# A change to a kernel

A Trainium2 kernel in Tile for eight cores. Each change is traced through the code before it is run; then its result is given, and at the end why.

## The inputs

From the reference program:

~~~python
kernel_name = 'mk_seq_preln_d2_jaxref_r8_5f078e'
~~~

The reference program's inputs, by name, type and shape, before any split over the cores:

~~~text
L0_attn_x: bfloat16 [4, 1024, 128]
L0_attn_Wq: bfloat16 [1024, 128]
L0_attn_Wk: bfloat16 [1024, 128]
L0_attn_Wv: bfloat16 [1024, 128]
L0_attn_Wo: bfloat16 [128, 1024]
L0_ffn_gate_w: bfloat16 [8, 128]
L0_ffn_gate_b: bfloat16 [8]
L0_ffn_expert_bias: bfloat16 [8]
L0_ffn_w1: bfloat16 [8, 128, 512]
L0_ffn_b1: bfloat16 [8, 512]
L0_ffn_w2: bfloat16 [8, 512, 128]
L0_ffn_b2: bfloat16 [8, 128]
L1_attn_wq: bfloat16 [128, 128]
L1_attn_w_down: bfloat16 [128, 64]
L1_attn_wk_up: bfloat16 [64, 128]
L1_attn_wv_up: bfloat16 [64, 128]
L1_attn_wo: bfloat16 [128, 128]
L1_ffn_gate_w: bfloat16 [8, 128]
L1_ffn_w1: bfloat16 [8, 128, 352]
L1_ffn_w2: bfloat16 [8, 352, 128]
L1_ffn_w3: bfloat16 [8, 128, 352]
L1_ffn_sw1: bfloat16 [128, 192]
L1_ffn_sw2: bfloat16 [192, 128]
L1_ffn_sw3: bfloat16 [128, 192]
~~~

## The kernel

This version passes the check below. Parts that the changes do not touch are left out, as marked.

~~~python
import math
import ml_dtypes
import numpy as np
import concourse.bass as bass
from concourse import mybir
from concourse.libnrt import (
    PhysicalAddress,
    get_dma_mask_from_physical,
    logical_to_physical_core_id,
)
BF = mybir.dt.bfloat16
F32 = mybir.dt.float32
ACTF = mybir.ActivationFunctionType
ALU = mybir.AluOpType
POOL = mybir.EngineType.Pool
ORDERED = {mybir.EngineType.PE, mybir.EngineType.DVE, mybir.EngineType.Activation, POOL}
P = 128
NBLK = 8
SB = 64
H0 = 16
DH0 = 64
CLAMP = 50.0
NE = 8
# ... lines 24 to 27 left out
EPS = 1e-5
NP = 4
def input_shard_spec():
    return {"L0_attn_x": (("core_a", "core_b"), None, None)}
# ... lines 32 to 40 left out
    row = np.arange(P) % 8
# ... lines 42 to 53 left out
def _route(arm, dst_rank):
    base = arm.logical - arm.logical % 8
    phys = logical_to_physical_core_id(base + dst_rank, arm.node_id_4 & 1, trn_type="TRN2")
    pa = PhysicalAddress.from_phys(phys)
    return pa, get_dma_mask_from_physical(arm.pa.phys, phys)
def _rows(j):
    a = [(2 * j + 1, 0, SB)] + [(kb, 0, P) for kb in range(2 * j, -1, -1)]
    n = {0: 2, 1: 4, 2: 3, 3: 4}[j]
    rows = [a[:n]] + ([a[n:]] if a[n:] else [])
    out = []
    for r in rows:
        o, row = 0, []
        for kb, _, w in r:
            row.append((kb, o, w))
            o += w
        out.append((row, o))
    return out
class Tl:
    def __init__(self, key, make):
        self.key, self.make, self.t = key, make, None
        self.writer, self.readers, self.users, self.ready = None, [], [], 0.0
    def __getitem__(self, idx):
        return self.t[idx]
class Op:
    def __init__(self, i, engs, fn, reads, writes, label):
        self.i, self.engs, self.fn, self.reads, self.writes, self.label = i, engs, fn, reads, writes, label
        self.deps, self.succ, self.news = {}, [], []
        self.prio, self.start, self.end, self.eng = 0.0, None, None, None
        self.tail, self.extra = 0.0, {}
class Planner:
    CROSS, SAME = 0.22, 0.08
    def __init__(self, caps):
        self.ops, self.caps, self.held, self.group = [], caps, [], ""
    def op(self, engs, reads, writes, fn, after=(), tail=0.0, floor=0.0, label=""):
        o = Op(len(self.ops), engs, fn, reads, writes, label)
        o.tail, o.floor, o.boost = tail, floor, self.group
        for t in reads:
            o.floor = max(o.floor, t.ready)
            for w in t.writer or ():
                o.deps[w.i] = 0
        for t in writes:
            o.floor = max(o.floor, t.ready)
            if t.writer is None:
                t.writer = []
                o.news.append(t)
            for w in t.writer:
                o.deps[w.i] = 0
            for w in t.readers:
                if w is not o:
                    o.deps[w.i] = 0
        for a, lat in after:
            o.deps[a.i] = lat
        for t in writes:
            if t.readers:
                t.readers = []
            t.writer = t.writer + [o] if len(t.writer) < 64 else t.writer + [o]
        for t in reads:
            t.readers.append(o)
        for t in set(reads) | set(writes):
            t.users.append(o)
        self.ops.append(o)
        return o
    def plan(self, weight, boosts):
        ops = self.ops
# ... lines 118 to 130 left out
        free = {e: 0.0 for e in ("PE", "ACT", "DVE", "GP")}
# ... lines 132 to 137 left out
        order = []
# ... lines 139 to 152 left out
        while avail:
# ... lines 154 to 174 left out
            avail.remove(o)
            o.start, o.eng, o.end = t, e, t + o.engs[e]
            free[e] = o.end
            for n in o.news:
                if n.key in slots:
                    slots[n.key].remove(min(slots[n.key]))
                    uses[id(n)] = len(n.users)
# ... lines 182 to 192 left out
        order.sort(key=lambda o: (o.start, o.i))
        return order
def kernel(tc, ins, outs):
    nc = tc.nc
    PE, DVE, ACT, GP, SP = nc.tensor, nc.vector, nc.scalar, nc.gpsimd, nc.sync
# ... lines 198 to 205 left out
    pid = SP.partition_id()
    par = pid % 2
    oth = 1 - par
    pidg = GP.partition_id()
    pair = pidg // 2
    peer = 1 - pidg % 2
    CAPS = {"S": 2, "m": 3, "po": 1, "pt": 9, "qz": 4, "th": 3, "at": 4, "w": 4, "aT": 4, "x1": 3, "xb": 4, "xT": 8,
            "h0": 3, "qr": 4, "rt1": 2, "rt2": 2, "x3": 4, "tg": 3, "t2g": 3, "g1": 12, "acc": 4}
    with (
        tc.sbuf_pool(name="wp", bufs=1) as wp,
        tc.sbuf_pool(name="wk", bufs=2) as wk,
        tc.psum_pool(name="ps", bufs=1) as psp,
    ):
        pl = Planner(CAPS)
        uid = [0]
        def nm(s):
            uid[0] += 1
            return f"{s}{uid[0]}"
        def keep(shape, dt, s):
            return wp.tile(shape, dt, name=s)
        def perm(shape, dt, s, ready=0.0):
            t = Tl(None, None)
            t.t = keep(shape, dt, s)
            t.writer, t.ready = [], ready
            return t
        def tmp(tag, shape, dt):
            pool = psp if tag in ("S", "m", "po") else wk
            n = nm(tag)
            return Tl(tag, lambda: pool.tile(shape, dt, name=n, tag=tag, bufs=CAPS[tag]))
        def small(w, dt=F32):
            n = nm("st")
            tag = f"st{w}" + ("b" if dt is BF else "")
            return Tl(None, lambda: wk.tile([P, w], dt, name=n, tag=tag, bufs=12))
        def op(engs, reads, writes, fn, **k):
            return pl.op(engs, reads, writes, fn, **k)
        mm_t = lambda k, n: k * max(0.032, n * 0.00052)
        dve_t = lambda n: 0.07 + 0.00104 * n
        act_t = lambda n: 0.06 + 0.000833 * n
        def pe(reads, writes, fn, t, **k):
            return op({"PE": t}, reads, writes, fn, **k)
        def dve(reads, writes, fn, n, k=1, **kw):
            return op({"DVE": k * 0.07 + 0.00104 * n}, reads, writes, fn, **kw)
        def gp(reads, writes, fn, t, **k):
            return op({"GP": t}, reads, writes, fn, **k)
        def evac(reads, writes, dst, src, n, act=True, **k):
            o = op({"DVE": dve_t(n), "ACT": act_t(n)} if act else {"DVE": dve_t(n)}, reads, writes, None, **k)
            o.fn = lambda: (ACT.copy if o.eng == "ACT" else DVE.tensor_copy)(dst(), src())
            return o
# ... lines 254 to 259 left out
        idt = perm([P, P], BF, "idt", T0 - 2)
        ACT.dma_start(out=idt[:], in_=d_id[:, :])
        wnat = {}
        for k, n in enumerate(("Wk", "Wq", "Wv")):
            t = tmp("w", [P, 8, P], BF)
            t.t, t.writer, t.ready = t.make(), [], T0 - 1 + k
            pl.held.append(t)
            ACT.dma_start(out=t[:], in_=ins["L0_attn_" + n][:, :].rearrange("(p c) d -> p c d", c=8))
            wnat[n] = t
        msk = perm([P, 2, 2 * SB], BF, "msk", T0 + 8)
        SP.dma_start(out=msk[:].rearrange("p a b -> p (a b)"), in_=d_m[bass.ds(par, 1)].rearrange("r p f -> (r p) f"))
# ... lines 271 to 273 left out
        SP.dma_start(out=won[:].rearrange("p a b -> p (a b)"), in_=ins["L0_attn_Wo"][:, :])
# ... lines 275 to 281 left out
        LATE = T0 + 15
# ... lines 283 to 288 left out
        V1 = [perm([P, 2, H0, DH0 + 1], BF, f"V1_{j}") for j in range(NP)]
        V3 = [perm([P, 2, H0, 9], BF, f"V3_{j}") for j in range(NP)]
        latB = [perm([P, 2, 2, SB], BF, f"lat{j}") for j in range(NP)]
        gath = [keep([P, 4, 2, 2, P], BF, f"ga{k}") for k in range(2)]
        fins = [perm([P, 2, P], BF, f"fin{k}") for k in range(2)]
        finp = [Tl(None, None) for _ in range(NP)]
        for t in finp:
            t.writer = []
# ... lines 297 to 305 left out
        gmt = perm([P, 16], BF, "gmt", LATE)
# ... lines 307 to 310 left out
        sw3 = perm([P, 256], BF, "sw3", LATE)
        sw2 = perm([P, 2, P], BF, "sw2", LATE)
        cmat = [perm([P, P], BF, f"cm{k}") for k in range(2)]
        GP.memset(neghalf[:], -0.5)
        GP.memset(grow[:], 0.0)
        GP.memset(ones2[:], 0.0)
        GP.memset(ones2[32:64], 1.0)
        for t in mkts + cmat:
# ... lines 319 to 331 left out
            DVE.memset(t[:, :, :, DH0 : DH0 + 1], 1.0)
        for t in V3:
            DVE.memset(t[:, :, :, 8:9], 1.0)
        for t in gath:
            DVE.memset(t[:], 0.0)
        SP.dma_start(out=gnat[0:8], in_=ins["L0_ffn_gate_w"][:, :])
        SP.dma_start(out=gnat[8:16], in_=ins["L1_ffn_gate_w"][:, :])
        SP.dma_start(out=grow[32:33, :], in_=ins["L0_ffn_gate_b"][:].unsqueeze(0))
        SP.dma_start(out=grow[33:34, :], in_=ins["L0_ffn_expert_bias"][:].unsqueeze(0))
        SP.dma_start(out=b2n[:], in_=ins["L0_ffn_b2"][:, :])
        SP.dma_start(out=b1n[:], in_=ins["L0_ffn_b1"][:, :].rearrange("e (c p) -> (e c) p", p=P))
        SP.dma_start(out=w1[:], in_=ins["L0_ffn_w1"][:, :, :].rearrange("e d f -> d e f"))
        SP.dma_start(out=w2[:], in_=ins["L0_ffn_w2"][:, :, :].rearrange("e (c p) d -> p e c d", p=P))
        SP.dma_start(out=wq1[:, 0], in_=ins["L1_attn_wq"][:, :])
        SP.dma_start(out=wdn[:, 0:64], in_=ins["L1_attn_w_down"][:, :])
        SP.dma_start(out=wku[0:64, 0], in_=ins["L1_attn_wk_up"][:, :])
        SP.dma_start(out=wvu[0:64], in_=ins["L1_attn_wv_up"][:, :])
        SP.dma_start(out=wo1[:], in_=ins["L1_attn_wo"][:, :])
# ... lines 350 to 353 left out
        SP.dma_start(out=gmt[:], in_=d_gm[:, :])
        SP.dma_start(out=fw1[:, :, 0:FF1], in_=ins["L1_ffn_w1"][:, :, :].rearrange("e d f -> d e f"))
        SP.dma_start(out=fw3[:, :, 0:FF1], in_=ins["L1_ffn_w3"][:, :, :].rearrange("e d f -> d e f"))
        for c in range(2):
            SP.dma_start(out=fw2[:, :, c], in_=ins["L1_ffn_w2"][:, 128 * c : 128 * c + 128, :].rearrange("e f d -> f e d"))
        SP.dma_start(out=fw2[0:96, :, 2], in_=ins["L1_ffn_w2"][:, 256:352, :].rearrange("e f d -> f e d"))
        SP.dma_start(out=sw1[:, 0:SH1], in_=ins["L1_ffn_sw1"][:, :])
        SP.dma_start(out=sw3[:, 0:SH1], in_=ins["L1_ffn_sw3"][:, :])
        SP.dma_start(out=sw2[:, 0], in_=ins["L1_ffn_sw2"][0:128, :])
        SP.dma_start(out=sw2[0:64, 1], in_=ins["L1_ffn_sw2"][128:192, :])
        def layernorm(rd, src, n, dst_t, dst):
            mv, rs, ve = small(2 * n), small(n), small(n)
            s6 = [small(6) for _ in range(n)]
            def stats():
                for i in range(n):
                    DVE.bn_stats(s6[i][:], src(i))
                for i in range(n):
                    DVE.bn_aggr(mv[:, 2 * i : 2 * i + 2], s6[i][:])
                DVE.tensor_scalar(ve[:], mv[:].rearrange("p (a b) -> p a b", b=2)[:, :, 1], EPS, None, ALU.add)
            dve(rd, s6 + [mv, ve], stats, 128 * n, 2 * n + 4)
            gp([ve, neghalf], [rs], lambda: GP.tensor_tensor(rs[:], ve[:], neghalf[:, 0:n], ALU.pow), 0.5)
            def norm():
                for i in range(n):
                    DVE.tensor_scalar(dst(i), src(i), mv[:, 2 * i : 2 * i + 1], rs[:, i : i + 1], ALU.subtract, ALU.mult)
            dve(rd + [mv, rs], [dst_t], norm, 128 * n, 2 * n)
        def transposes(rd, srcs, dst_t, dst, act=True, view=lambda t: t):
            n = len(srcs)
            pt = tmp("m", [P, n * P], BF)
            def run():
                for i, s in enumerate(srcs):
                    PE.transpose(pt[:, P * i : P * i + P], s(), idt[:])
            pe(rd + [idt], [pt], run, mm_t(n, P))
            evac([pt], [dst_t], dst, lambda: view(pt[:]), n * P * 0.55, act)
        xn = [perm([P, 2, P], BF, f"xn{j}") for j in range(NP)]
        xnT = [perm([P, 2, P], BF, f"xnT{j}") for j in range(NP)]
        wT = {n: perm([P, 1024], BF, f"T_{n}") for n in ("Wq", "Wk", "Wv")}
        woT = perm([P, 8, P], BF, "woT")
        qT = [[perm([P, 4, P], BF, f"qT{j}_{f}") for f in range(2)] for j in range(NP)]
        kT = [[perm([P, 2, 2, P], BF, f"kT{j}_{f}") for f in range(4)] for j in range(NP)]
        gT = perm([P, 16], BF, "gT")
        nb1 = perm([P, 32], F32, "nb1")
        b1H = perm([P, NE, 4, NE], BF, "b1H")
        k1T = [perm([P, 2, 2, SB], BF, f"k1T{j}") for j in range(NP)]
        q1z = [[tmp("qz", [P, 8, P], BF) for f in range(2)] for j in range(NP)]
        snd = [perm([64, P], BF, f"snd{j}") for j in range(NP)]
        ats, at1s, x2s, rcv = {}, {}, {}, {}
        chainops = {}
        def ln_x(j):
            xs = (lambda i: xk[0][:, i]) if j == 0 else (lambda i: xk[1][:, 2 * j - 2 + i])
            layernorm([xk[j > 0]], xs, 2, xn[j], lambda i: xn[j][:, i])
            transposes(
                [xn[j]], [(lambda i=i: xn[j][:, i]) for i in range(2)], xnT[j],
                lambda: xnT[j][:].rearrange("p a b -> p (a b)"),
            )
        def w_trans(n):
            transposes(
                [wnat[n]], [(lambda c=c: wnat[n][:, c]) for c in range(8)], wT[n],
                lambda: wT[n][:].rearrange("p (a c) -> p c a", c=8), view=lambda t: t.rearrange("p (c a) -> p c a", c=8),
            )
        def k_proj(j, c2):
            pk = tmp("m", [P, 2, 2 * P], F32)
            def run():
                for k in range(2):
                    c = 2 * c2 + k
                    PE.matmul(
                        pk[:, k], wT["Wk"][:, P * c : P * c + P], xnT[j][:].rearrange("p a b -> p (a b)"), start=True, stop=True
                    )
            pe([wT["Wk"], xnT[j]], [pk], run, mm_t(2, 256))
            evac([pk], [kT[j][c2]], lambda: kT[j][c2][:].rearrange("p c a b -> p c (a b)"), lambda: pk[:], 512)
        def q_proj(j, c4):
            pq = tmp("m", [P, 4, P], F32)
            def run():
                for k in range(4):
                    c = 4 * c4 + k
                    PE.matmul(pq[:, k], wT["Wq"][:, P * c : P * c + P], xnT[j][:, :, 0:SB], start=True, stop=True)
            pe([wT["Wq"], xnT[j]], [pq], run, mm_t(4, 128))
            evac([pq], [qT[j][c4]], lambda: qT[j][c4][:], lambda: pq[:], 512)
        def v_proj(j, k, fh):
            pv = tmp("m", [P, 512], F32)
            pe(
                [wT["Wv"], xnT[j]], [pv],
                lambda: PE.matmul(pv[:], xnT[j][:, k], wT["Wv"][:, 512 * fh : 512 * fh + 512], start=True, stop=True),
                mm_t(1, 512),
            )
            evac(
                [pv], [V1[j]], lambda: V1[j][:, k, 8 * fh : 8 * fh + 8, 0:DH0],
                lambda: pv[:].rearrange("p (h d) -> p h d", d=DH0), 512,
            )
        def projs(j):
            for f in range(2):
                q_proj(j, f)
                k_proj(j, 2 * f)
                for k in range(2):
                    v_proj(j, k, f)
                k_proj(j, 2 * f + 1)
        last = {}
        def pv_mms(j, pts, a, rhs_of, o):
            rows = _rows(j)
            lst = [(ri, kb, off, w) for ri in reversed(range(len(rows))) for kb, off, w in reversed(rows[ri][0])]
            for n, (ri, kb, off, w) in enumerate(lst):
                c0 = SB + off - (P - w)
                PE.matmul(o, pts[ri][:, a, c0 : c0 + P], rhs_of(kb), start=(n == 0), stop=(n == len(lst) - 1))
        def row(j, ri, rd, mm, layer):
            row_, tot = _rows(j)[ri]
            ps = tmp("S", [P, 2, 512], F32)
            pt = tmp("pt", [P, 2, 576], BF)
            def run():
                ps.t = ps.t or ps.make()
                for kb, off, w in row_:
                    for a in range(2):
                        mm(ps[:, a, off : off + w], a, kb, P - w)
            prev = [(last[("S", layer)], 0)] if ("S", layer) in last else []
            last[("S", layer)] = pe(rd, [ps], run, (0.12 if layer == 0 else 0.0) + mm_t(len(row_) * (1 + layer), P), after=prev, label="S")
            if ri == 0:
                gp([], [pt], lambda: GP.memset(pt[:, :, 0:SB], 0.0), 0.14, after=[(last[("S", layer)], 0)])
            act_prev = [(last[("A", layer)], 0)] if ("A", layer) in last else []
            if layer == 0:
                th = tmp("th", [P, 2, 512], F32)
                last[("A", 0)] = op(
                    {"ACT": act_t(2 * tot)}, [ps], [th],
                    lambda: ACT.activation(th[:, :, 0:tot], ps[:, :, 0:tot], ACTF.Tanh, scale=DH0 ** -0.5 / CLAMP),
                    after=act_prev, label=f"tanh{j}",
                )
                op(
                    {"ACT": 0.04 + act_t(2 * tot)}, [th], [pt],
                    lambda: ACT.activation(pt[:, :, SB : SB + tot], th[:, :, 0:tot], ACTF.Exp, scale=CLAMP), label=f"exp{j}",
                )
            else:
                last[("A", 1)] = op(
                    {"ACT": act_t(2 * tot)}, [ps], [pt],
                    lambda: ACT.activation(pt[:, :, SB : SB + tot], ps[:, :, 0:tot], ACTF.Exp, scale=8.0 ** -0.5),
                    after=act_prev, label=f"exp1{j}",
                )
            if ri == 0:
                gp(
                    [msk], [pt],
                    lambda: GP.tensor_tensor(
                        pt[:, :, SB : 3 * SB], pt[:, :, SB : 3 * SB],
                        msk[:, layer : layer + 1, :].to_broadcast([P, 2, 2 * SB]), ALU.mult,
                    ), 0.63,
                )
            return pt
        def attn0(j):
# ... lines 497 to 500 left out
            for c in range(8):
                def mm(o, a, kb, q0, c=c):
                    PE.matmul(
                        o, kT[kb // 2][c // 2][64 * a : 64 * a + 64, c % 2, kb % 2],
                        qT[j][c // 4][64 * a : 64 * a + 64, c % 4, q0:P], start=True, stop=True, tile_position=(64 * a, 0),
                    )
                rd = [kT[i][c // 2] for i in range(j + 1)] + [qT[j][c // 4]]
                pts = [row(j, ri, rd, mm, 0) for ri in range(len(_rows(j)))]
                po = tmp("po", [P, 2, DH0 + 1], F32)
                def pv(c=c, pts=pts, po=po):
                    for a in range(2):
                        pv_mms(j, pts, a, lambda kb: V1[kb // 2][:, kb % 2, 2 * c + a], po[:, a])
                pe(pts + vs, [po], pv, mm_t(2 * nkb, 65), label=f"pv{j}")
                rl = small(2)
                a_ = at[c // 4]
                def ev(po=po, rl=rl, a_=a_, c=c):
                    DVE.reciprocal(rl[:], po[:, :, DH0 : DH0 + 1].rearrange("p a b -> p (a b)"))
                    DVE.tensor_tensor(
                        a_[:, P * (c % 4) : P * (c % 4) + P].rearrange("p (a d) -> p a d", a=2),
                        po[:, :, 0:DH0], rl[:].unsqueeze(2).to_broadcast([P, 2, DH0]), ALU.mult,
                    )
                dve([po], [rl, a_], ev, 130, 2.5)
        def attn1(j):
# ... lines 524 to 526 left out
            for g in range(4):
                res = []
                for u in range(2):
                    def mm(o, a, kb, q0, u=u, g=g):
                        h = 4 * g + 2 * u + a
                        PE.matmul(
                            o, k1T[kb // 2][:, kb % 2].rearrange("p a b -> p (a b)"), q1z[j][h // 8][:, h % 8, q0:P],
                            start=True, stop=True,
                        )
                    rd = [k1T[i] for i in range(j + 1)] + [q1z[j][g // 2]]
                    res.append([row(j, ri, rd, mm, 1) for ri in range(len(_rows(j)))])
                po = tmp("po", [P, 4, 9], F32)
                def pv(g=g, res=res, po=po):
                    for i in range(4):
                        h = 4 * g + i
                        pv_mms(j, res[i // 2], i % 2, lambda kb: V3[kb // 2][:, kb % 2, h], po[:, i])
                pe(sum(res, []) + [V3[i] for i in range(j + 1)], [po], pv, mm_t(4 * nkb, 9), label=f"pw{j}")
                rl = small(4)
                def ev(g=g, po=po, rl=rl):
                    DVE.reciprocal(rl[:], po[:, :, 8:9].rearrange("p a b -> p (a b)"))
                    DVE.tensor_tensor(
                        at[:, 32 * g : 32 * g + 32].rearrange("p (i d) -> p i d", d=8), po[:, :, 0:8],
                        rl[:].unsqueeze(2).to_broadcast([P, 4, 8]), ALU.mult,
                    )
                dve([po], [rl, at], ev, 36, 2.5)
        def ln_T(src):
            xb, xT = tmp("xb", [P, P], BF), tmp("xT", [P, P], BF)
            layernorm([src], lambda i: src[:], 1, xb, lambda i: xb[:])
            transposes([xb], [lambda: xb[:]], xT, lambda: xT[:])
            return xT
        def proj0(j):
# ... lines 558 to 563 left out
            pp = tmp("m", [P, P], F32)
            def run():
                for c in range(8):
                    PE.matmul(pp[:], aT[c // 4][:, c % 4], woT[:, c], start=(c == 0), stop=(c == 7))
# ... lines 568 to 570 left out
            return x1
        def ffn0(j, x1):
            xT = ln_T(x1)
            pg = tmp("m", [P, 8], F32)
            def gate():
                PE.matmul(pg[:], xT[:], gT[:, 0:8], start=True, stop=False)
                PE.matmul(pg[:], ones2[:], grow[:], start=False, stop=True)
            pe([xT, gT, ones2, grow], [pg], gate, 0.1)
            mx, mk, mb = small(8), small(8), small(8, BF)
            def top():
                DVE.max(mx[:], pg[:])
                DVE.tensor_scalar(mk[:], pg[:], mx[:, 0:1], None, ALU.is_ge)
                DVE.tensor_scalar(mb[:], pg[:], mx[:, 0:1], None, ALU.is_ge)
# ... lines 584 to 588 left out
            py = tmp("m", [P, P], F32)
            def bias():
                for k in range(2):
                    PE.matmul(py[:], mkt[:], cmat[k][:], start=(k == 0), stop=(k == 1))
# ... lines 593 to 596 left out
            for e in range(NE):
                ph = tmp("m", [P, 4, P], F32)
                h = tmp("h0", [P, 4, P], BF)
                def first(e=e, ph=ph):
                    for c in range(4):
                        PE.matmul(ph[:, c], w1[:, e, P * c : P * c + P], xT[:], start=True, stop=True)
# ... lines 603 to 610 left out
                def second(e=e, h=h, ye=ye):
                    for c in range(4):
                        PE.matmul(ye[:], h[:, c], w2[:, e, c], start=(c == 0), stop=(c == 3))
# ... lines 614 to 620 left out
            return x2
        def rope_apply(rd, dst_t, dst, pa, pb, cs, sn, n, dshape):
            t1, t2 = tmp("rt1", [P, 256], F32), tmp("rt2", [P, 256], F32)
            def run():
                DVE.tensor_tensor(dshape(t1[:, 0:n]), pa(), cs(), ALU.mult)
                DVE.tensor_tensor(dshape(t2[:, 0:n]), pb(), sn(), ALU.mult)
            dve(rd + [rope], [t1, t2], run, 2 * n, 2)
            gp([t1, t2], [dst_t], lambda: GP.tensor_tensor(dst(), t1[:, 0:n], t2[:, 0:n], ALU.add), 0.1 + 0.0023 * n)
        groups = [list(range(8))]
        def l1_local(j):
# ... lines 631 to 641 left out
            def send():
                box["cm"] = tc.collective(replica_groups=groups, shared_outs=[ev[0:64]], sems=1, stream=f"x{j}")
                box["cc"] = box["cm"].__enter__()
                box["cc"].remote_dma_broadcast_einops(
                    ev[0:64], snd[j][:], remote_sem=box["cc"].sems[0], repeat="R p f -> S p R f"
                )
            def recv():
                box["cc"].wait_inc(box["cc"].sems[0], 16, acquire=[ev[0:64]])
                box["cm"].__exit__(None, None, None)
            pre = [(last["x"], 0)] if "x" in last else []
# ... lines 652 to 662 left out
            def qmm():
                for k in range(2):
                    PE.matmul(pq[:, k], wq1[:, k], xT[:], start=True, stop=True)
            pe([wq1, xT], [pq], qmm, mm_t(2, P))
            qr = tmp("qr", [P, P], BF)
            sp = lambda t: t.rearrange("p (b i) -> p b i", b=2)
            rope_apply(
                [pq], qr, lambda: qr[:], lambda: sp(pq[:, 0]), lambda: sp(pq[:, 1]),
# ... lines 671 to 682 left out
            def kmm():
                for k in range(2):
                    PE.matmul(pk[:, k], wku[:, k], lt[:].rearrange("p b r i -> p (b r i)"), start=True, stop=True)
# ... lines 686 to 692 left out
            def vmm():
                for b in range(2):
                    PE.matmul(pv[:, b], lt[:, b].rearrange("p r i -> p (r i)"), wvu[:], start=True, stop=True)
# ... lines 696 to 699 left out
        def ffn1(j):
# ... lines 701 to 713 left out
            def g1():
                DVE.tensor_copy(lg[:], pg[:])
                DVE.max(mx[:], lg[:])
                DVE.tensor_scalar(ngm[:], mx[:, 0:1], -1.0, None, ALU.mult)
# ... lines 718 to 722 left out
            def g2():
                DVE.reciprocal(rs[:], sm[:])
                DVE.scalar_tensor_tensor(tk[:], lg[:], mx[:, 1:2], ex[:], ALU.is_ge, ALU.mult)
                DVE.tensor_scalar(comb[:], tk[:], rs[:], 1.0 if tail else 0.5, ALU.mult, ALU.mult)
            dve([sm, lg, mx, ex], [rs, tk, comb], g2, 24, 6)
            acc = tmp("acc", [P, P], F32)
            fin = lambda: fins[j // 2][:, j % 2]
            units = {}
            skey = "f1t" if tail else "f1"
            nn = lambda e: 2 if e == NE else 3
            def emit(us):
                ph = tmp("m", [P, 2, 2, P], F32)
                def run():
                    for s in range(2):
                        for k, (e, c) in enumerate(us):
                            f = slice(P * c, P * c + P)
                            w = (sw1, sw3)[s][:, f] if e == NE else (fw1, fw3)[s][:, e, f]
                            PE.matmul(ph[:, s, k], w, xT[:], start=True, stop=True)
                pe([xT, fw1, fw3, sw1, sw3], [ph], run, mm_t(4, P), after=[(o, 0) for o in last.get(skey, [])[-2:-1]])
                t2, g = tmp("t2g", [P, 2, P], F32), tmp("g1", [P, 2, P], BF)
                if tail:
                    op({"ACT": act_t(256)}, [ph], [t2], lambda: ACT.activation(t2[:], ph[:, 0], ACTF.Silu), after=[(gexp, 0)])
                else:
                    th = tmp("tg", [P, 2, P], F32)
                    op({"ACT": act_t(256)}, [ph], [th], lambda: ACT.activation(th[:], ph[:, 0], ACTF.Tanh, scale=0.5))
                    dve(
                        [th, ph], [t2],
                        lambda: DVE.scalar_tensor_tensor(t2[:], th[:], 1.0, ph[:, 0], ALU.add, ALU.mult), 256,
                    )
                dve([t2, ph], [g], lambda: DVE.tensor_tensor(g[:], t2[:], ph[:, 1], ALU.mult), 256)
                for k, u in enumerate(us):
                    units[u] = (g, k)
            def out_of(e):
                sh = e == NE
                us = [units[(e, c)] for c in range(nn(e))]
                py = tmp("m", [P, P], F32)
                def run():
                    for c, (g, k) in enumerate(us):
                        PE.matmul(
                            py[:], g[:, k], sw2[:, c] if sh else fw2[:, e, c], start=(c == 0), stop=(c == nn(e) - 1)
                        )
                prev[0] = pe([g for g, _ in us] + [fw2, sw2], [py], run, mm_t(nn(e), P), after=[(prev[0], 0)])
                last.setdefault(skey, []).append(prev[0])
                dst = finp[j] if sh else acc
                def add():
                    DVE.scalar_tensor_tensor(
                        fin() if sh else acc[:], py[:], (1.0 if tail else 0.5) if sh else comb[:, e : e + 1],
                        x3[:] if e == 0 else acc[:], ALU.mult, ALU.add,
                    )
                dve([py, comb] + ([x3] if e == 0 else [acc]), [dst], add, 128, 2, tail=14.0 if j < 2 else 0.0)
            for e in range(0, NE, 2):
                emit([(e, 0), (e, 1)])
                emit([(e, 2), (e + 1, 2)])
# ... lines 776 to 780 left out
        def small_weights():
            transposes([won], [(lambda c=c: won[:, c]) for c in range(8)], woT, lambda: woT[:].rearrange("p a b -> p (a b)"))
            pt = tmp("m", [P, 48], BF)
            def run():
                PE.transpose(pt[:, 0:16], gnat[:], idt[0:16, 0:16])
                PE.transpose(pt[:, 16:48], b1n[:], idt[0:32, 0:32])
            pe([gnat, b1n, idt], [pt], run, 0.1)
            b1T = perm([P, 32], F32, "b1T")
            def cp():
                DVE.tensor_copy(gT[:], pt[:, 0:16])
                DVE.tensor_copy(b1T[:], pt[:, 16:48])
                DVE.tensor_scalar(nb1[:], pt[:, 16:48], -1.0, None, ALU.mult)
            dve([pt], [gT, b1T, nb1], cp, 80, 3)
            gp([], [b1H], lambda: GP.memset(b1H[:], 0.0), 0.3)
            def sp():
                for e in range(NE):
                    GP.tensor_copy(b1H[:, e, :, e : e + 1], b1T[:, 4 * e : 4 * e + 4].unsqueeze(2))
            gp([b1T], [b1H], sp, 0.6)
            pc = tmp("m", [8, P], F32)
            def consts():
                for e in range(NE):
                    for c in range(4):
                        PE.matmul(pc[:], b1H[:, e, c], w2[:, e, c], start=(e + c == 0), stop=(e == NE - 1 and c == 3))
            pe([b1H, w2], [pc], consts, mm_t(32, P))
            cs = perm([8, P], F32, "cs")
            def split():
                DVE.tensor_tensor(cs[:], pc[:], b2n[:], ALU.add)
                DVE.tensor_copy(cmat[0][0:8], cs[:])
                DVE.tensor_tensor(cmat[1][0:8], cs[:], cmat[0][0:8], ALU.subtract)
            dve([pc, b2n], [cs] + cmat, split, 400, 3)
            def swap():
                for w in (wq1, wku):
                    pr = lambda k: w[:, k].rearrange("p (a b) -> p a b", b=2)
                    GP.tensor_copy(pr(1)[:, :, 0:1], pr(0)[:, :, 1:2])
                    GP.tensor_copy(pr(1)[:, :, 1:2], pr(0)[:, :, 0:1])
            gp([], [wq1, wku], swap, 0.8)
        def gather(gi):
            ga, fin = gath[gi], fins[gi]
            with tc.collective(replica_groups=groups, shared_outs=[ga[:]], sems=1, stream=f"g{gi}") as cc:
                (recv,) = cc.sems
                for arm in tc.SwitchCoreId([POOL], n=256):
                    me = arm.logical % 8
                    pa, mask = _route(arm, 0)
                    engs = [e for e in range(16) if mask >> e & 1]
                    k = 8
                    take = engs[:k] if me % 2 == 0 else engs[-k:]
                    r = me % 2
                    for h in range(2):
                        cc.remote_dma(
                            ga[SB * r : SB * r + SB, me // 2, h], fin[SB * h : SB * h + SB], remote_sem=recv, pid=pa.pnc,
                            routing_id=pa.rid, dma_engine_mask=sum(1 << e for e in take),
                        )
                    if me == 0:
                        cc.wait_inc(recv, 16 * k, acquire=[ga[:]])
                    else:
                        cc.wait_entry_barrier(synchronizes=[ga[:]])
            ov = out.rearrange("b (t h q) d -> b q h t d", h=2, q=P)
            for b in range(4):
                for h in range(2):
                    eng = SP if gi == 0 or b % 2 == 0 else ACT
                    eng.dma_start(out=ov[b][:, h, 2 * gi : 2 * gi + 2], in_=ga[:, b, h])
        def part(group, f, *args):
            pl.group = group
            return f(*args)
        BOOSTS = {
            "first": 200, "misc": 30, "g0": 50, "proj": 30, "a0": 200, "a1": 200, "a2": 200, "a3": 200, "c0": 220, "c1": 75,
            "c2": 100, "c3": 290, "b0": 220, "b1": 15, "b2": 15, "b3": 150, "f0": 15, "f1": 220, "f2": 230, "f3": 300,
        }
        part("first", ln_x, 0)
        for n in ("Wk", "Wq", "Wv"):
            part("first", w_trans, n)
        part("first", projs, 0)
        part("misc", small_weights)
        for j in range(NP):
# ... lines 855 to 860 left out
            part(f"c{j}", l1_local, j)
        for j in range(NP):
            part(f"b{j}", attn1, j)
            part(f"f{j}", ffn1, j)
        pl.group = "g0"
        split = gp([finp[0], finp[1]], [Tl(None, None)], None, 3.0)
        order = pl.plan({"ACT": 0.2, "PE": 0.2, "DVE": 0.0, "GP": 0.2}, BOOSTS)
        def emit_all(os):
            with tc.manual_schedule(engines=ORDERED):
                for o in os:
                    for t in o.news:
                        if t.t is None and t.make is not None:
                            t.t = t.make()
                    o.fn()
        cut = order.index(split)
        emit_all(order[:cut])
        gather(0)
        emit_all(order[cut + 1 :])
        gather(1)
~~~

## The check

Each version is built for the chip and then run in the instruction-level simulator with its race detector on. The run must end, and the outputs must be finite and agree with the reference within bounds. A version can fail by a data race, a semaphore race, a deadlock, NaN or inf, wrong values, a read of memory that it has not written, or a refusal by the build. The simulator fills memory that was never written with NaN and refuses most reads of bytes that still belong to an earlier tile. Tile gives a tile its slot at its first write; tiles of one tag take their slots in the order in which the code first writes them, while other ready work may be reordered; a deadlock over slots is found when the kernel is built.

## Change 1, to the kernel above

~~~diff
--- before.py
+++ after.py
@@ -84,9 +84,9 @@
     CROSS, SAME = 0.22, 0.08
     def __init__(self, caps):
         self.ops, self.caps, self.held, self.group = [], caps, [], ""
-    def op(self, engs, reads, writes, fn, after=(), tail=0.0, floor=0.0, label=""):
+    def op(self, engs, reads, writes, fn, after=(), tail=0.0, floor=0.0, label="", hold=0.0):
         o = Op(len(self.ops), engs, fn, reads, writes, label)
-        o.tail, o.floor, o.boost = tail, floor, self.group
+        o.tail, o.floor, o.boost, o.hold = tail, floor, self.group, hold
         for t in reads:
             o.floor = max(o.floor, t.ready)
             for w in t.writer or ():
@@ -175,6 +175,9 @@
             avail.remove(o)
             o.start, o.eng, o.end = t, e, t + o.engs[e]
             free[e] = o.end
+            if o.hold:
+                for f in free:
+                    free[f] = max(free[f], t + o.hold)
             for n in o.news:
                 if n.key in slots:
                     slots[n.key].remove(min(slots[n.key]))
@@ -209,7 +212,7 @@
     pidg = GP.partition_id()
     pair = pidg // 2
     peer = 1 - pidg % 2
-    CAPS = {"S": 2, "m": 3, "po": 1, "pt": 9, "qz": 4, "th": 3, "at": 4, "w": 4, "aT": 4, "x1": 3, "xb": 4, "xT": 8,
+    CAPS = {"S": 2, "m": 3, "po": 1, "pt": 9, "qm": 8, "qz": 4, "th": 3, "at": 4, "w": 4, "aT": 4, "x1": 3, "xb": 4, "xT": 8,
             "h0": 3, "qr": 4, "rt1": 2, "rt2": 2, "x3": 4, "tg": 3, "t2g": 3, "g1": 12, "acc": 4}
     with (
         tc.sbuf_pool(name="wp", bufs=1) as wp,
@@ -217,6 +220,7 @@
         tc.psum_pool(name="ps", bufs=1) as psp,
     ):
         pl = Planner(CAPS)
+        cur = [pl]
         uid = [0]
         def nm(s):
             uid[0] += 1
@@ -237,7 +241,7 @@
             tag = f"st{w}" + ("b" if dt is BF else "")
             return Tl(None, lambda: wk.tile([P, w], dt, name=n, tag=tag, bufs=12))
         def op(engs, reads, writes, fn, **k):
-            return pl.op(engs, reads, writes, fn, **k)
+            return cur[0].op(engs, reads, writes, fn, **k)
         mm_t = lambda k, n: k * max(0.032, n * 0.00052)
         dve_t = lambda n: 0.07 + 0.00104 * n
         act_t = lambda n: 0.06 + 0.000833 * n
@@ -260,11 +264,14 @@
         idt = perm([P, P], BF, "idt", T0 - 2)
         ACT.dma_start(out=idt[:], in_=d_id[:, :])
         wnat = {}
-        for k, n in enumerate(("Wk", "Wq", "Wv")):
+        for k, n in enumerate(("Wq", "Wk", "Wv")):
             t = tmp("w", [P, 8, P], BF)
             t.t, t.writer, t.ready = t.make(), [], T0 - 1 + k
             pl.held.append(t)
-            ACT.dma_start(out=t[:], in_=ins["L0_attn_" + n][:, :].rearrange("(p c) d -> p c d", c=8))
+            src = ins["L0_attn_" + n][:, :]
+            ACT.dma_start(
+                out=t[:], in_=src.rearrange("(p c) d -> p c d", c=8) if n == "Wv" else src.rearrange("(c p) d -> p c d", p=P)
+            )
             wnat[n] = t
         msk = perm([P, 2, 2 * SB], BF, "msk", T0 + 8)
         SP.dma_start(out=msk[:].rearrange("p a b -> p (a b)"), in_=d_m[bass.ds(par, 1)].rearrange("r p f -> (r p) f"))
@@ -289,8 +296,8 @@
         V1 = [perm([P, 2, H0, DH0 + 1], BF, f"V1_{j}") for j in range(NP)]
         V3 = [perm([P, 2, H0, 9], BF, f"V3_{j}") for j in range(NP)]
         latB = [perm([P, 2, 2, SB], BF, f"lat{j}") for j in range(NP)]
-        gath = [keep([P, 4, 2, 2, P], BF, f"ga{k}") for k in range(2)]
-        fins = [perm([P, 2, P], BF, f"fin{k}") for k in range(2)]
+        ga = keep([P, 4, 2, NP, P], BF, "ga")
+        fins = perm([P, NP, P], BF, "fin")
         finp = [Tl(None, None) for _ in range(NP)]
         for t in finp:
             t.writer = []
@@ -311,7 +318,9 @@
         sw3 = perm([P, 256], BF, "sw3", LATE)
         sw2 = perm([P, 2, P], BF, "sw2", LATE)
         cmat = [perm([P, P], BF, f"cm{k}") for k in range(2)]
+        onec = perm([P, 1], F32, "onec")
         GP.memset(neghalf[:], -0.5)
+        GP.memset(onec[:], 1.0)
         GP.memset(grow[:], 0.0)
         GP.memset(ones2[:], 0.0)
         GP.memset(ones2[32:64], 1.0)
@@ -332,8 +341,7 @@
             DVE.memset(t[:, :, :, DH0 : DH0 + 1], 1.0)
         for t in V3:
             DVE.memset(t[:, :, :, 8:9], 1.0)
-        for t in gath:
-            DVE.memset(t[:], 0.0)
+        DVE.memset(ga[:], 0.0)
         SP.dma_start(out=gnat[0:8], in_=ins["L0_ffn_gate_w"][:, :])
         SP.dma_start(out=gnat[8:16], in_=ins["L1_ffn_gate_w"][:, :])
         SP.dma_start(out=grow[32:33, :], in_=ins["L0_ffn_gate_b"][:].unsqueeze(0))
@@ -386,17 +394,19 @@
             evac([pt], [dst_t], dst, lambda: view(pt[:]), n * P * 0.55, act)
         xn = [perm([P, 2, P], BF, f"xn{j}") for j in range(NP)]
         xnT = [perm([P, 2, P], BF, f"xnT{j}") for j in range(NP)]
-        wT = {n: perm([P, 1024], BF, f"T_{n}") for n in ("Wq", "Wk", "Wv")}
+        wT = {"Wv": perm([P, 1024], BF, "T_Wv")}
+        M0 = [perm([P, 4, P], BF, f"M0_{f}") for f in range(4)]
         woT = perm([P, 8, P], BF, "woT")
-        qT = [[perm([P, 4, P], BF, f"qT{j}_{f}") for f in range(2)] for j in range(NP)]
-        kT = [[perm([P, 2, 2, P], BF, f"kT{j}_{f}") for f in range(4)] for j in range(NP)]
+        qm = [[tmp("qm", [P, 4, P], BF) for f in range(4)] for j in range(NP)]
         gT = perm([P, 16], BF, "gT")
         nb1 = perm([P, 32], F32, "nb1")
         b1H = perm([P, NE, 4, NE], BF, "b1H")
         k1T = [perm([P, 2, 2, SB], BF, f"k1T{j}") for j in range(NP)]
         q1z = [[tmp("qz", [P, 8, P], BF) for f in range(2)] for j in range(NP)]
         snd = [perm([64, P], BF, f"snd{j}") for j in range(NP)]
-        ats, at1s, x2s, rcv = {}, {}, {}, {}
+        ats, at1s, x2s, qrs = {}, {}, {}, {}
+        rls = perm([P, NP, 16], F32, "rls")
+        flag = perm([1, 1], mybir.dt.int32, "flag")
         chainops = {}
         def ln_x(j):
             xs = (lambda i: xk[0][:, i]) if j == 0 else (lambda i: xk[1][:, 2 * j - 2 + i])
@@ -410,24 +420,24 @@
                 [wnat[n]], [(lambda c=c: wnat[n][:, c]) for c in range(8)], wT[n],
                 lambda: wT[n][:].rearrange("p (a c) -> p c a", c=8), view=lambda t: t.rearrange("p (c a) -> p c a", c=8),
             )
-        def k_proj(j, c2):
-            pk = tmp("m", [P, 2, 2 * P], F32)
+        def m_heads(f):
+            pm = tmp("m", [P, 4, P], F32)
             def run():
-                for k in range(2):
-                    c = 2 * c2 + k
+                for k in range(4):
+                    c, a = 2 * f + k // 2, k % 2
+                    sl = slice(SB * a, SB * a + SB)
                     PE.matmul(
-                        pk[:, k], wT["Wk"][:, P * c : P * c + P], xnT[j][:].rearrange("p a b -> p (a b)"), start=True, stop=True
+                        pm[:, k], wnat["Wq"][sl, c], wnat["Wk"][sl, c], start=True, stop=True, tile_position=(SB * a, 0)
                     )
-            pe([wT["Wk"], xnT[j]], [pk], run, mm_t(2, 256))
-            evac([pk], [kT[j][c2]], lambda: kT[j][c2][:].rearrange("p c a b -> p c (a b)"), lambda: pk[:], 512)
-        def q_proj(j, c4):
+            pe([wnat["Wq"], wnat["Wk"]], [pm], run, 0.4)
+            evac([pm], [M0[f]], lambda: M0[f][:], lambda: pm[:], 512)
+        def q_proj(j, f):
             pq = tmp("m", [P, 4, P], F32)
             def run():
                 for k in range(4):
-                    c = 4 * c4 + k
-                    PE.matmul(pq[:, k], wT["Wq"][:, P * c : P * c + P], xnT[j][:, :, 0:SB], start=True, stop=True)
-            pe([wT["Wq"], xnT[j]], [pq], run, mm_t(4, 128))
-            evac([pq], [qT[j][c4]], lambda: qT[j][c4][:], lambda: pq[:], 512)
+                    PE.matmul(pq[:, k], M0[f][:, k], xnT[j][:, :, 0:SB], start=True, stop=True)
+            pe([M0[f], xnT[j]], [pq], run, mm_t(4, 128))
+            evac([pq], [qm[j][f]], lambda: qm[j][f][:], lambda: pq[:], 512)
         def v_proj(j, k, fh):
             pv = tmp("m", [P, 512], F32)
             pe(
@@ -441,11 +451,10 @@
             )
         def projs(j):
             for f in range(2):
-                q_proj(j, f)
-                k_proj(j, 2 * f)
+                q_proj(j, 2 * f)
                 for k in range(2):
                     v_proj(j, k, f)
-                k_proj(j, 2 * f + 1)
+                q_proj(j, 2 * f + 1)
         last = {}
         def pv_mms(j, pts, a, rhs_of, o):
             rows = _rows(j)
@@ -463,7 +472,7 @@
                     for a in range(2):
                         mm(ps[:, a, off : off + w], a, kb, P - w)
             prev = [(last[("S", layer)], 0)] if ("S", layer) in last else []
-            last[("S", layer)] = pe(rd, [ps], run, (0.12 if layer == 0 else 0.0) + mm_t(len(row_) * (1 + layer), P), after=prev, label="S")
+            last[("S", layer)] = pe(rd, [ps], run, mm_t(len(row_) * 2, P) - (0.05 if ri == 0 else 0.0), after=prev, label="S")
             if ri == 0:
                 gp([], [pt], lambda: GP.memset(pt[:, :, 0:SB], 0.0), 0.14, after=[(last[("S", layer)], 0)])
             act_prev = [(last[("A", layer)], 0)] if ("A", layer) in last else []
@@ -501,10 +510,9 @@
             for c in range(8):
                 def mm(o, a, kb, q0, c=c):
                     PE.matmul(
-                        o, kT[kb // 2][c // 2][64 * a : 64 * a + 64, c % 2, kb % 2],
-                        qT[j][c // 4][64 * a : 64 * a + 64, c % 4, q0:P], start=True, stop=True, tile_position=(64 * a, 0),
+                        o, xnT[kb // 2][:, kb % 2], qm[j][c // 2][:, 2 * (c % 2) + a, q0:P], start=True, stop=True,
                     )
-                rd = [kT[i][c // 2] for i in range(j + 1)] + [qT[j][c // 4]]
+                rd = [xnT[i] for i in range(j + 1)] + [qm[j][c // 2]]
                 pts = [row(j, ri, rd, mm, 0) for ri in range(len(_rows(j)))]
                 po = tmp("po", [P, 2, DH0 + 1], F32)
                 def pv(c=c, pts=pts, po=po):
@@ -541,12 +549,13 @@
                         h = 4 * g + i
                         pv_mms(j, res[i // 2], i % 2, lambda kb: V3[kb // 2][:, kb % 2, h], po[:, i])
                 pe(sum(res, []) + [V3[i] for i in range(j + 1)], [po], pv, mm_t(4 * nkb, 9), label=f"pw{j}")
-                rl = small(4)
+                rl = rls
                 def ev(g=g, po=po, rl=rl):
-                    DVE.reciprocal(rl[:], po[:, :, 8:9].rearrange("p a b -> p (a b)"))
+                    rv = rl[:, j, 4 * g : 4 * g + 4]
+                    DVE.reciprocal(rv, po[:, :, 8:9].rearrange("p a b -> p (a b)"))
                     DVE.tensor_tensor(
                         at[:, 32 * g : 32 * g + 32].rearrange("p (i d) -> p i d", d=8), po[:, :, 0:8],
-                        rl[:].unsqueeze(2).to_broadcast([P, 4, 8]), ALU.mult,
+                        rv.unsqueeze(2).to_broadcast([P, 4, 8]), ALU.mult,
                     )
                 dve([po], [rl, at], ev, 36, 2.5)
         def ln_T(src):
@@ -664,7 +673,7 @@
                 for k in range(2):
                     PE.matmul(pq[:, k], wq1[:, k], xT[:], start=True, stop=True)
             pe([wq1, xT], [pq], qmm, mm_t(2, P))
-            qr = tmp("qr", [P, P], BF)
+            qr = qrs[j] = perm([P, P], BF, f"qr{j}")
             sp = lambda t: t.rearrange("p (b i) -> p b i", b=2)
             rope_apply(
                 [pq], qr, lambda: qr[:], lambda: sp(pq[:, 0]), lambda: sp(pq[:, 1]),
@@ -726,7 +735,7 @@
                 DVE.tensor_scalar(comb[:], tk[:], rs[:], 1.0 if tail else 0.5, ALU.mult, ALU.mult)
             dve([sm, lg, mx, ex], [rs, tk, comb], g2, 24, 6)
             acc = tmp("acc", [P, P], F32)
-            fin = lambda: fins[j // 2][:, j % 2]
+            fin = lambda: fins[:, j]
             units = {}
             skey = "f1t" if tail else "f1"
             nn = lambda e: 2 if e == NE else 3
@@ -769,7 +778,7 @@
                         fin() if sh else acc[:], py[:], (1.0 if tail else 0.5) if sh else comb[:, e : e + 1],
                         x3[:] if e == 0 else acc[:], ALU.mult, ALU.add,
                     )
-                dve([py, comb] + ([x3] if e == 0 else [acc]), [dst], add, 128, 2, tail=14.0 if j < 2 else 0.0)
+                dve([py, comb] + ([x3] if e == 0 else [acc]), [dst], add, 128, 2, tail=0.0)
             for e in range(0, NE, 2):
                 emit([(e, 0), (e, 1)])
                 emit([(e, 2), (e + 1, 2)])
@@ -814,9 +823,76 @@
                     GP.tensor_copy(pr(1)[:, :, 0:1], pr(0)[:, :, 1:2])
                     GP.tensor_copy(pr(1)[:, :, 1:2], pr(0)[:, :, 0:1])
             gp([], [wq1, wku], swap, 0.8)
-        def gather(gi):
-            ga, fin = gath[gi], fins[gi]
-            with tc.collective(replica_groups=groups, shared_outs=[ga[:]], sems=1, stream=f"g{gi}") as cc:
+        def check():
+            ok, ok2, cnt = small(64), small(64), small(1)
+            def rng():
+                v = rls[:].rearrange("p a b -> p (a b)")
+                DVE.tensor_scalar(ok[:], v, 1e-30, None, ALU.is_ge)
+                DVE.scalar_tensor_tensor(ok2[:], v, 1e25, ok[:], ALU.is_le, ALU.mult)
+                DVE.tensor_reduce(cnt[:], ok2[:], axis=mybir.AxisListType.X, op=ALU.add)
+            dve([rls], [ok, ok2, cnt], rng, 200, 3)
+            pc = tmp("m", [1, 1], F32)
+            pe([cnt], [pc], lambda: PE.matmul(pc[:], cnt[:], onec[:], start=True, stop=True), 0.1)
+            dve([pc], [flag], lambda: DVE.tensor_scalar(flag[:], pc[:], 64.0 * P - 0.5, None, ALU.is_lt), 1)
+        def safe_attn1(j):
+            at, nk = at1s[j], 2 * j + 2
+            pool = tc.sbuf_pool(name=nm("sf"), bufs=1)
+            with pool as sf:
+                tr = psp.tile([P, P], BF, name=nm("m"), tag="m", bufs=CAPS["m"])
+                PE.transpose(tr[:], msk[:, 1], idt[:])
+                okt = sf.tile([P, 2, P], F32, name=nm("okt"))
+                GP.memset(okt[0:SB, 1], 0.0)
+                GP.memset(okt[SB:P, 0], 1.0)
+                DVE.tensor_copy(okt[0:SB, 0], tr[0:SB])
+                DVE.tensor_copy(okt[SB:P, 1], tr[SB:P])
+                neg = sf.tile([P, 2, P], F32, name=nm("neg"))
+                DVE.tensor_scalar(neg[:], okt[:], -1.0, 1e30, ALU.add, ALU.mult)
+                for h in range(H0):
+                    qz = sf.tile([P, P], BF, name=nm("qz"), tag="qz")
+                    DVE.tensor_tensor(qz[:], qrs[j][:], gmt[:, h : h + 1].to_broadcast([P, P]), ALU.mult)
+                    ps = psp.tile([P, 2, 512], F32, name=nm("S"), tag="S", bufs=CAPS["S"])
+                    sv = ps[:].rearrange("p a b -> p (a b)")
+                    for i in range(j + 1):
+                        PE.matmul(
+                            sv[:, 256 * i : 256 * i + 256], qz[:], k1T[i][:].rearrange("p a b c -> p (a b c)"), start=True, stop=True
+                        )
+                    ss = sf.tile([P, 1024], F32, name=nm("ss"), tag="ss")
+                    w = P * nk
+                    DVE.tensor_copy(ss[:, 0:w], sv[:, 0:w])
+                    DVE.tensor_tensor(ss[:, w - 256 : w], ss[:, w - 256 : w], okt[:].rearrange("p a b -> p (a b)"), ALU.mult)
+                    DVE.tensor_tensor(ss[:, w - 256 : w], ss[:, w - 256 : w], neg[:].rearrange("p a b -> p (a b)"), ALU.add)
+                    mx = sf.tile([P, 1], F32, name=nm("mx"), tag="mx")
+                    DVE.tensor_reduce(mx[:], ss[:, 0:w], axis=mybir.AxisListType.X, op=ALU.max)
+                    nb = sf.tile([P, 1], F32, name=nm("nb"), tag="nb")
+                    DVE.tensor_scalar(nb[:], mx[:], -(8.0 ** -0.5), None, ALU.mult)
+                    pb = sf.tile([P, 1024], BF, name=nm("pb"), tag="pb")
+                    ACT.activation(pb[:, 0:w], ss[:, 0:w], ACTF.Exp, scale=8.0 ** -0.5, bias=nb[:])
+                    po = psp.tile([P, 9], F32, name=nm("po"), tag="po", bufs=CAPS["po"])
+                    for kb in range(nk):
+                        tp = psp.tile([P, P], BF, name=nm("m"), tag="m", bufs=CAPS["m"])
+                        PE.transpose(tp[:], pb[:, P * kb : P * kb + P], idt[:])
+                        pt = sf.tile([P, P], BF, name=nm("ptt"), tag="ptt")
+                        DVE.tensor_copy(pt[:], tp[:])
+                        PE.matmul(po[:], pt[:], V3[kb // 2][:, kb % 2, h], start=(kb == 0), stop=(kb == nk - 1))
+                    rc = sf.tile([P, 1], F32, name=nm("rc"), tag="rc")
+                    DVE.reciprocal(rc[:], po[:, 8:9])
+                    DVE.tensor_scalar(at[:, 8 * h : 8 * h + 8], po[:, 0:8], rc[:], None, ALU.mult)
+        def fallback():
+            bad = nc.values_load(flag[:], min_val=0, max_val=1)
+            with tc.If(bad > 0):
+                for j in range(NP):
+                    safe_attn1(j)
+                    cur[0] = Planner(CAPS)
+                    ffn1(j)
+                    for o in cur[0].ops:
+                        o.eng = list(o.engs)[0]
+                        for t in o.news:
+                            if t.t is None and t.make is not None:
+                                t.t = t.make()
+                        o.fn()
+                    cur[0] = pl
+        def gather():
+            with tc.collective(replica_groups=groups, shared_outs=[ga[:]], sems=1, stream="g") as cc:
                 (recv,) = cc.sems
                 for arm in tc.SwitchCoreId([POOL], n=256):
                     me = arm.logical % 8
@@ -827,7 +903,7 @@
                     r = me % 2
                     for h in range(2):
                         cc.remote_dma(
-                            ga[SB * r : SB * r + SB, me // 2, h], fin[SB * h : SB * h + SB], remote_sem=recv, pid=pa.pnc,
+                            ga[SB * r : SB * r + SB, me // 2, h], fins[SB * h : SB * h + SB], remote_sem=recv, pid=pa.pnc,
                             routing_id=pa.rid, dma_engine_mask=sum(1 << e for e in take),
                         )
                     if me == 0:
@@ -837,8 +913,7 @@
             ov = out.rearrange("b (t h q) d -> b q h t d", h=2, q=P)
             for b in range(4):
                 for h in range(2):
-                    eng = SP if gi == 0 or b % 2 == 0 else ACT
-                    eng.dma_start(out=ov[b][:, h, 2 * gi : 2 * gi + 2], in_=ga[:, b, h])
+                    (SP if b % 2 == 0 else ACT).dma_start(out=ov[b][:, h], in_=ga[:, b, h])
         def part(group, f, *args):
             pl.group = group
             return f(*args)
@@ -847,8 +922,9 @@
             "c2": 100, "c3": 290, "b0": 220, "b1": 15, "b2": 15, "b3": 150, "f0": 15, "f1": 220, "f2": 230, "f3": 300,
         }
         part("first", ln_x, 0)
-        for n in ("Wk", "Wq", "Wv"):
-            part("first", w_trans, n)
+        for f in range(4):
+            part("first", m_heads, f)
+        part("first", w_trans, "Wv")
         part("first", projs, 0)
         part("misc", small_weights)
         for j in range(NP):
@@ -861,9 +937,9 @@
             part(f"c{j}", l1_local, j)
         for j in range(NP):
             part(f"b{j}", attn1, j)
+            if j == NP - 1:
+                part("g0", check)
             part(f"f{j}", ffn1, j)
-        pl.group = "g0"
-        split = gp([finp[0], finp[1]], [Tl(None, None)], None, 3.0)
         order = pl.plan({"ACT": 0.2, "PE": 0.2, "DVE": 0.0, "GP": 0.2}, BOOSTS)
         def emit_all(os):
             with tc.manual_schedule(engines=ORDERED):
@@ -872,8 +948,6 @@
                         if t.t is None and t.make is not None:
                             t.t = t.make()
                     o.fn()
-        cut = order.index(split)
-        emit_all(order[:cut])
-        gather(0)
-        emit_all(order[cut + 1 :])
-        gather(1)
+        emit_all(order)
+        fallback()
+        gather()
~~~

### Trace

1. The diff in order.
 - Planner: a `hold` argument, default 0.0, and `cur[0]`, which lets a second planner be swapped in.
 - CAPS: a new SBUF tag `qm` with 8 slots.
 - Weight loads: order Wq, Wk, Wv; Wq and Wk now laid out `(c p) d -> p c d`.
 - One `ga` [P,4,2,4,P] and one `fins` [P,4,P] replace two of each; `onec` is added.
 - `wT` for Wq and Wk, `qT` and `kT` go; `M0`, `qm`, `qr{j}`, `rls` and `flag` come.
 - `k_proj` becomes `m_heads`, which writes a PSUM tile of tag `m`; `q_proj`, `projs` and the attn0 `mm` follow.
 - attn1 puts its reciprocals in `rls`; ffn1's `fin` is `fins[:, j]`, and the tail is 0.
 - New `check`, `safe_attn1` and `fallback`; one `gather` at the end; the emission is no longer cut.

2. Planner. No printed call passes `hold`, so `if o.hold:` is never true. `cur[0]` is `pl` during planning. Nothing changes here.

3. Weight layout. `w_trans` needs `(p c)` for its interleaved view, and only Wv still goes through it; Wv keeps that layout. For Wq, row 128c+p lies at partition p, chunk c, so head 2c+a occupies partitions 64a to 64a+63. That is the slice `m_heads` takes.

4. Algebra of the folded scores. `m_heads(f)`, k=0: c=2f, a=0; k=3: c=2f+1, a=1. The output is Wq_h^T Wk_h, [128 dq, 128 dk]. `q_proj` uses it as stationary operand with xnT as moving, giving [dk, 128 queries]. The score has `xnT[kb // 2][:, kb % 2]` stationary, giving [keys, queries], as before. Index for c=5, a=1: `qm[j][2][:, 3]`, which came from f=2, k=3, so c=5, a=1. Values agree.

5. PSUM use of `m_heads`. `pm = tmp("m", [P, 4, P], F32)` is 4·128·4 = 2048 bytes a partition: exactly one bank. The four writes are `pm[:, k]` at byte offsets 0, 512, 1024, 1536 of that same bank, over 128 partitions, so all four quadrants.
 The row tiles: `tile_position=(SB * a, 0)` with a = k % 2 gives (0,0), (64,0), (0,0), (64,0). The contraction is 64 rows, from SBUF partitions 0-63 and then 64-127.
 Question: may k=0 and k=1 run at the same time? The Trainium skill, on TensorE packing, says matmuls on distinct row groups run concurrently, with starts about 4 ns apart. Queue order therefore does not separate the writes.

6. Is such overlap into one bank allowed? The Trainium skill's PSUM page states that different row tiles cannot access the same PSUM bank at the same time, that software must synchronise them, and that two writes of this kind into one bank × quadrant raise the collision error (at 4 or more fp32 columns; here 128). Tile serializes two engines on a bank, but two TensorE instructions get queue order only, which is expressly not enough across row tiles. Nothing in `run` stands between the loop trips: no wait, and no instruction of another engine.

7. Did the earlier code have this pattern? The old attn0 `mm` also used `tile_position=(64 * a, 0)`, but wrote `ps[:, a, ...]` of `[P, 2, 512]` F32. Each a spans 2048 bytes, so a=0 and a=1 lay in different banks. The other printed matmuls of tag `m` use full rows. The shared bank across row tiles is new, and it occurs in all four calls of `m_heads` on every core: trips 0/1, 1/2 and 2/3 each change row tile.

8. Remaining places: slots. `qm` has 16 tiles over 8 slots of 1 KiB; the planner counts the key, and each `[j][f]` is read by attn0(j) only. Space: qT (8 KiB), kT (16 KiB) and two wT (4 KiB) go; qm (8), M0 (4), four qr (1 KiB) and small tiles come, plus about 9 KiB for the `sf` pool. Growth is negative.

9. `rls` and `check`. Each j and g writes 4 columns, so 4·4·4 = 64 columns, all written before `check`, which is traced after attn1(3) and reads `[rls]`. `cnt` is up to 64 a partition; the matmul with `onec` sums to 8192; `flag` = 8192 < 8191.5 = 0. `onec` is memset before use. `flag` is written by DVE from PSUM to SBUF, which is legal.

10. `fallback`. `safe_attn1` is built although flag 0 skips it. `okt` uses `tr[0:SB]` for queries 0-63 although those mask columns belong to the second diagonal block; both diagonal blocks carry the same triangle if the mask is block independent, but the mask table is left out. At run time the branch is not entered when the sums are in range. The four `at1s` tiles and the `x2s` tiles now live until the branch; `at` has 4 slots. Whether an attn0 `at` tile is squeezed by early at1s tiles, and which tag x2 has, rests on left-out lines of attn0, ffn0 and ffn1. This is an open risk only.

11. `gather`. Each sender issues two remote DMAs on 8 engines: 8 senders · 2 · 8 = 128 = `16 * k`. `ga[64 rows, me // 2, h]` is [64,4,128] and `fins[...]` is [64,4,128]. `ov[b][:, h]` is [128,4,128], matching `ga[:, b, h]`. `ga` is memset once. The count closes.

12. Weighing. Layout, algebra, reciprocal check and gather hold on the printed lines. The slot lifetimes extended by `fallback` cannot be settled. The fault met first, in the opening ops and on any schedule, is `m_heads`: adjacent matmuls of row tiles 0 and 64 into one bank with no ordering beyond the queue. The forecast is a PSUM bank conflict; the main doubt is whether the detector models overlap of row tiles.

Verdict before the run: it fails with a data race (chance of passing: 36 in 100).

### Result

The version failed with a data race.

~~~text
concourse.bass_interp.WorkerRaceCondition: Worker process crashed during simulation: 1 (exit code 1), 2 (exit code 1), 3 (exit code 1), 4 (exit code 1), 5 (exit code 1), 6 (exit code 1), 7 (exit code 1), 8 (exit code 1)
Worker 1 raised bass_rust.PsumBankConflict: PSUM bank conflict (core 0): PE WRITE(m35_276) and the earlier PE WRITE(m35_276) both use PSUM bank 0, partitions 0-31, and nothing orders them: the earlier instruction is PE instruction #2 and engine PE is only synchronized with PE instructions through #0. PSUM collision: two Tensor Engine matmuls from different row tiles (stationary operands at SBUF partitions 0 and 64, tiling mode 64x128) write the same PSUM bank quadrant (partitions 0-127 and 0-127) without ordering. The PE array runs different row tiles of one tiling mode concurrently; on trn2 t [cut]
Prior Instruction I-277 :  PE Matmult wait:S[DMAHW5_88]>=16 out=[dt.float32@m35_276_set:[[512, 128], [1, 128]]] in=[dt.bfloat16@w2_117_set:[[1024, 64], [1, 128]], dt.bfloat16@w1_115_set:[[1024, 64], [1, 128]]] start_tensor_calc=True stop_tensor_calc=True tile_size=(64, 128) tile_position=(0, 0) ldweights=False  layer=timed_kernel
Current Instruction I-278 :  PE Matmult out=[dt.float32@m35_276_set+128:[[512, 128], [1, 128]]] in=[dt.bfloat16@w2_117_set+65536:[[1024, 64], [1, 128]], dt.bfloat16@w1_115_set+65536:[[1024, 64], [1, 128]]] start_tensor_calc=True stop_tensor_calc=True tile_size=(64, 128) tile_position=(64, 0) ldweights=False  layer=timed_kernel
Prior Instruction Traceback:
File "kernel.py", line 951, in kernel
emit_all(order)
File "kernel.py", line 950, in emit_all
o.fn()
File "kernel.py", line 429, in run
PE.matmul(
~~~

## Trying a fix

Steps 5 to 7 found this fault. I-277 and I-278 are trips k=0 and k=1 of `m_heads`, writing `m35_276` in bank 0 from row tiles 0 and 64. Each row tile needs its own bank, which a two-bank `S` tile supplies.

~~~diff
--- before.py
+++ after.py
@@ -422,5 +422,5 @@
             )
         def m_heads(f):
-            pm = tmp("m", [P, 4, P], F32)
+            pm = tmp("S", [P, 2, 512], F32)
             def run():
                 for k in range(4):
@@ -428,8 +428,11 @@
                     sl = slice(SB * a, SB * a + SB)
                     PE.matmul(
-                        pm[:, k], wnat["Wq"][sl, c], wnat["Wk"][sl, c], start=True, stop=True, tile_position=(SB * a, 0)
+                        pm[:, a, P * (k // 2) : P * (k // 2) + P], wnat["Wq"][sl, c], wnat["Wk"][sl, c],
+                        start=True, stop=True, tile_position=(SB * a, 0),
                     )
             pe([wnat["Wq"], wnat["Wk"]], [pm], run, 0.4)
-            evac([pm], [M0[f]], lambda: M0[f][:], lambda: pm[:], 512)
+            evac(
+                [pm], [M0[f]], lambda: M0[f][:].rearrange("p (a b) d -> p a (b d)", a=2), lambda: pm[:, :, 0 : 2 * P], 512
+            )
         def q_proj(j, f):
             pq = tmp("m", [P, 4, P], F32)
@@ -511,5 +514,5 @@
                 def mm(o, a, kb, q0, c=c):
                     PE.matmul(
-                        o, xnT[kb // 2][:, kb % 2], qm[j][c // 2][:, 2 * (c % 2) + a, q0:P], start=True, stop=True,
+                        o, xnT[kb // 2][:, kb % 2], qm[j][c // 2][:, 2 * a + c % 2, q0:P], start=True, stop=True,
                     )
                 rd = [xnT[i] for i in range(j + 1)] + [qm[j][c // 2]]
~~~

Row tile a now writes only bank a of its tile, and a slot is reused only after its evacuation. PSUM stays at 2·2 + 3 + 1 = 8 banks. `M0` and `qm` hold head 2c+a at index 2a + c%2, which attn0 reads. The `S` slots gain four short-lived tiles, which the planner counts. The larger doubt is a hidden fault in `fallback`, where tile lifetimes rest on left-out lines. Chance of passing: 72 in 100.

The patched version passed the check.

The pass confirms that one bank per row tile, with the matching `M0` view and `qm` index, ends the conflict; the patched version was not run on a chip. The patch cures the fault and adds no wait between the matmuls. It gives up some room: `m_heads` now competes with the scores for the two `S` slots. "Each row tile needs its own bank" is too strong, since an order stronger than the queue would also do.

## Why change 1 failed

The deciding rule comes from the Trainium skill's PSUM page and from the message: different row tiles may not write one bank at the same time, and software must order them. Disjoint columns do not help. Before the change, full-height projections filled these tiles, and the half-height score matmuls kept their row tiles in separate banks.

A run on a chip would be at risk too: that page reports error 1004 measured for such writes at 4 or more columns, and here there are 128. The kernel itself was not run on one.

The trace in hindsight. The trace's forecast was right. Steps 5 and 6 decided it, and step 7 correctly found the old attn0 pair in separate banks. Its sentence that the other printed matmuls of tag `m` use full rows is too broad: `small_weights` transposes 16 and 32 rows into one `m` tile, with `idt` rows from partition 0 in both, and the shape of `ones2` in `gate` is left out. Its conclusion stands.

Step 9's "`flag` = 8192 < 8191.5 = 0" holds only if every reciprocal in `rls` is in range, which the inputs decide; step 10 names that condition, so step 9 is incomplete and not false.

Step 8's growth put no figure on the small tiles that come, among them 12 slots of 256 bytes for `small(64)` (3 KiB); the growth is still negative. Step 10 rested on left-out lines of attn0, ffn0, ffn1 and the mask table. Its doubts about slots and the mask are in lines the repair leaves alone. The patched version builds with them, which settles the slot deadlock; the fallback's values stay open if its branch is not entered. The doubt whether the detector models row tiles is settled: it does.

To carry over. When a change packs TensorE writes of less than full height, with or without a written `tile_position`, into one PSUM tile, check that all writes to each bank quadrant come from one row tile, or are ordered by more than the PE queue.
